# A change to a kernel

A Trainium2 kernel in raw Bass. Each change is traced through the code before it is run; then its result is given, and at the end why.

## The inputs

From the reference program:

~~~python
kernel_name = 'mk_conv_seq_d4_conv_nchw512_r2_53d69e'
~~~

The reference program's inputs, by name, type and shape:

~~~text
x: float32 [8, 256, 32, 32]
L0_conv_concepts: float32 [128, 32]
L0_conv_w_theta: float32 [32, 256]
L0_conv_w_phi: float32 [32, 256]
L0_conv_w_g: float32 [32, 256]
L0_conv_w_o: float32 [256, 32]
L0_conv_gamma_sa: float32 []
L0_conv_gamma_moca: float32 []
L1_conv_conv_w: float32 [10, 256]
L1_conv_conv_b: float32 [10]
L1_conv_lin1_w: float32 [40, 10]
L1_conv_lin2_w: float32 [10, 40]
L1_conv_gamma: float32 [1]
L2_conv_gn_scale: float32 [256]
L2_conv_gn_bias: float32 [256]
L2_conv_w_qkv: float32 [768, 256]
L2_conv_b_qkv: float32 [768]
L2_conv_w_proj: float32 [256, 256]
L2_conv_b_proj: float32 [256]
L3_conv_norm_w: float32 [256]
L3_conv_norm_b: float32 [256]
L3_conv_qkv_w: float32 [768, 256]
L3_conv_qkv_b: float32 [768]
L3_conv_proj_w: float32 [256, 256]
L3_conv_proj_b: float32 [256]
~~~

## The kernel

This version passes the check below. Parts that the changes do not touch are left out, as marked.

~~~python
from contextlib import ExitStack
import concourse.bass as bass
from concourse import mybir
B, C, N, P = 8, 256, 1024, 128
CT = C // P
HALF = 512
MT = N // P
D = 32
H = P // D
K = 10
STEPS = 2 * MT
EXPS = H * STEPS
BANKS = 3
POOL_TILES = (0, 1, 2, 4, 5)
POOL_SUMS = len(POOL_TILES) - 1
FIRST_SUMMED = 3
INVERT_AT = 2
SPREAD_AT = 5
NHEAD = C // D
EPS = 1e-5
QK_COLS = CT * 2 * 2 * P
V_COLS = CT * C
P_COLS = CT * C
W3_COLS = CT * 3 * C
PAIRS = 8
TOK = 8
QUARTER = N // 4
UNITS = 8
FRONT_UNITS = ((), (0, 1), (2,), (3,), (4,), (5,), (6, 7), ())
class Tally:
    def __init__(self, banks=BANKS):
        self.base, self.k, self.banks, self.first = 0, 0, banks, 0
    def add(self, n=1):
        self.k += n
        return self.base + self.k
    def now(self):
        return self.base + self.k
    def slot(self):
        return self.first + (self.k - 1) % self.banks
    def restart(self, banks, first=0):
        self.base, self.k, self.banks, self.first = self.base + self.k, 0, banks, first
    def enter(self, turn, per):
        self.start, self.per = self.base + self.k, per
        self.base, self.k = self.start + turn * per, 0
    def leave(self, turns):
        assert self.k == self.per
        self.base, self.k = self.start + turns * self.per, 0
def wait(eng, sem, value):
    if isinstance(value, int) and value <= 0:
        return
    eng.wait_ge(sem, value)
def wait_apart(eng, sem, value, passed):
    if isinstance(value, int) and value <= 0:
        return
    eng.wait_ge(sem, value)
    if not isinstance(value, int):
        eng.sem_inc(passed, 1)
DVE_SHARE = {"v": 7, "post": 6, "stats": 25, "gn": 6, "qk": 15, "max": 6, "spread": 6}
# ... lines 59 to 88 left out
AFTER = [("reread", 0), ("add", 0, 0), ("encode", 0), ("concepts", 0), ("add", 0, 1), ("softmax", 0),
# ... lines 90 to 92 left out
START = []
# ... lines 94 to 96 left out
def after_jobs():
    jobs = [[] for _ in range(STEPS)]
    jobs[2].append(("spread", -1))
    jobs[MT + SPREAD_AT].append(("spread", 0))
    for n, stage in enumerate(AFTER[:-H]):
        jobs[3 + n // 2].append(stage)
    return jobs
def first_jobs():
    maxima = [("max", h, t, half) for h in range(H) for t in range(MT) for half in range(2)]
    jobs = {("concepts", 1): [("stats",)], ("softmax", 1): [("gn", 0)], ("turn", 1): [("gn", 1)],
            ("add", 1, 0): [("qk", n // 2, n % 2, 0) for n in range(4)],
            ("add", 1, 1): [("v", 0), ("v", 1)]}
    for stage, n in ((("classes",), 4), (("norms",), 6), (("pool",), 2), (("hidden",), 3), (("gates",), 4),
                     (("regate",), 2), (("write", 0), 6), (("write", 1), 6), (("write", 2), 6),
                     (("write", 3), 6)):
        jobs[stage] = maxima[:n]
        maxima = maxima[n:]
    return jobs, maxima + [("qk", n // 2, n % 2, 1) for n in range(4)]
def program(nc, x, w_l0, w_o, concepts, concepts_t, gammas, conv_w, conv_wt, conv_b, lin1_t, lin2_t,
            qk_pack, v_pack, p_pack, w3_pack, b3_row, p3_pack, masks, consts, out):
    f32, f32r, bf16 = mybir.dt.float32, mybir.dt.float32r, mybir.dt.bfloat16
    ALU, ACT, AX = mybir.AluOpType, mybir.ActivationFunctionType, mybir.AxisListType
# ... lines 119 to 121 left out
    with ctx:
        def sb(name, shape, dt=f32):
            return ctx.enter_context(nc.sbuf_tensor(name, shape, dt))
        def sem(name):
            return ctx.enter_context(nc.semaphore(name))
        X = sb("X", [P, B, CT, N])
        QS = [sb(f"QS{i}", [3 * D + 2, H, N], f32r) for i in range(2)]
        KS = [sb(f"KS{i}", [3 * D + 2, H, N], f32r) for i in range(2)]
        HI = sb("HI", [P, 2, N], f32r)
        LO = sb("LO", [P, 2, N], f32r)
        VT = [sb(f"VT{i}", [P, MT, P]) for i in range(2)]
        PR = sb("PR", [P, 4, 2 * HALF])
        ACC = sb("ACC", [P, 2, 2 * HALF])
        OHU = [sb(f"OHU{i}", [P, 2, HALF]) for i in range(2)]
        OH = [[OHU[i][:, h, :] for h in range(2)] for i in range(2)]
        RC = sb("RC", [P, HALF])
        R16 = sb("R16", [P, HALF // D])
        MX = sb("MX", [P, H, MT, 2])
        NM = sb("NM", [P, H, MT])
        NMH = sb("NMH", [P, H, MT], f32r)
        NML = sb("NML", [P, H, MT], f32r)
        ONES = sb("ONES", [P, P])
        XIN, XRES, XN = X[:, 0], X[:, 1], X[:, 2]
        WREG = X[:, 3].rearrange("p t n -> p (t n)")
        WREG2 = X[:, 4].rearrange("p t n -> p (t n)")
        WREG3 = X[:, 6].rearrange("p t n -> p (t n)")
        WQK_ALL = WREG[:, 0:QK_COLS + 8]
        WQK = WQK_ALL[:, 0:QK_COLS].rearrange("p (t u w c) -> p t u w c", t=CT, u=2, w=2)
        BQK = WQK_ALL[:, QK_COLS:QK_COLS + 4].rearrange("p (u w) -> p u w", u=2)
        GNS = WQK_ALL[:, QK_COLS + 4:QK_COLS + 6]
        GNB = WQK_ALL[:, QK_COLS + 6:QK_COLS + 8]
        V_AT = QK_COLS + P
        WV_ALL = WREG[:, V_AT:V_AT + V_COLS + C]
        WV = WV_ALL[:, 0:V_COLS].rearrange("p (t c) -> p t c", t=CT)
        BV = WV_ALL[:, V_COLS:V_COLS + C]
        WP_ALL = WREG2[:, 0:P_COLS + CT]
        WP = WP_ALL[:, 0:P_COLS].rearrange("p (t c) -> p t c", t=CT)
        BP = WP_ALL[:, P_COLS:P_COLS + CT]
# ... lines 160 to 167 left out
        TWO = slice(3 * D, 3 * D + 2)
        B3 = WREG2[TWO, P_COLS + 8:P_COLS + 8 + C]
        MASKS = WREG2[0:TOK, P_COLS + 8 + C:P_COLS + 8 + C + P + 64]
        DEEP = [PR[:, n, :] for n in range(4)] + [X[:, b, n, :] for b in (5, 7) for n in range(2)]
        def exps(i, s, pair):
            return DEEP[(2 * s + pair) % (4 if i is None else 8)]
        QD = [X[:, 3].rearrange("p t n -> p (t n)").rearrange("p (n h) -> p n h", h=NHEAD),
              X[:, 5].rearrange("p t n -> p (t n)").rearrange("p (n h) -> p n h", h=NHEAD)]
        KD = [HI.rearrange("p a n -> p (a n)").bitcast(f32).rearrange("p (g n) -> p g n", g=NHEAD),
              X[:, 7].rearrange("p t n -> p (t n)").rearrange("p (g n) -> p g n", g=NHEAD)]
        LOV = LO.rearrange("p a n -> p (a n)").bitcast(f32).rearrange("p (i c) -> p i c", c=C)
        VTV = [VT[n].rearrange("p m c -> p (m c)").rearrange("p (i c) -> p i c", c=C) for n in range(2)]
        VC = [[LOV[:, i, :] for i in range(MT)], [VTV[i // 4][:, i % 4, :] for i in range(MT)]]
        PV = [PR[:, 2 * n:2 * n + 2, :].rearrange("p a q -> p (a q)") for n in range(2)]
        M3 = sb("M3", [P, PAIRS * 4])
        R3 = sb("R3", [P, 2, PAIRS * 4])
        OT = ACC[:, :, :]
        MA = sb("MA", [TOK, P], bf16)
        MB = sb("MB", [TOK, HALF], bf16)
        ONE2 = KS[0][:, 0, 0:P]
        BZ = KS[0][:, 0, P:P + C]
        BN6 = sb("BN6", [P, CT, 2, 6])
        MV = sb("MV", [P, CT, 2])
        MG = sb("MG", [P, CT])
        DEV = sb("DEV", [P, CT])
        S2 = sb("S2", [P, CT])
        VE = sb("VE", [P, CT])
        RSTD = sb("RSTD", [P, CT])
        GA = sb("GA", [P, CT])
        GT = sb("GT", [P, CT])
        GB = sb("GB", [P, CT])
        MHALF = sb("MHALF", [P, CT])
        CST = sb("CST", [P, 4 * P + H])
        IDENT, GROUP, BLOCK, BMASK = (CST[:, 0:P], CST[:, P:2 * P], CST[:, 2 * P:3 * P], CST[:, 3 * P:3 * P + H])
        SPREAD = CST[:, 3 * P + H:4 * P + H]
        WL0 = sb("WL0", [P, CT, 3 * D])
        WO = sb("WO", [P, H, C])
        CON = sb("CON", [P, D])
        CONT = sb("CONT", [P, H, P])
        GAM = sb("GAM", [P, 3])
        CW = sb("CW", [P, C])
        CW3 = sb("CW3", [P, C])
        CWT = sb("CWT", [P, CT, D])
        CB = sb("CB", [P, 1])
        L1T = sb("L1T", [P, 4 * K])
        L2T = sb("L2T", [4 * K, D])
        ZB = sb("ZB", [P, P])
        RW = sb("RW", [P, 1])
        RWS = sb("RWS", [P, 1])
        WORK = [(HI.rearrange("p a n -> p (a n)").bitcast(f32), LO.rearrange("p a n -> p (a n)").bitcast(f32)),
                (PR[:, 0:2, :].rearrange("p a n -> p (a n)"), PR[:, 2:4, :].rearrange("p a n -> p (a n)"))]
        LATC = [OHU[g].rearrange("p h q -> p (h q)") for g in range(2)]
        LAT = [VT[g].rearrange("p t c -> p (t c)") for g in range(2)]
        ENC = sb("ENC", [P, HALF])
        E = [WORK[g][0].rearrange("p (j q) -> p j q", q=P) for g in range(2)]
        PT = [WORK[g][1].rearrange("p (j q) -> p j q", q=HALF) for g in range(2)]
        OM = [WORK[g][0][:, 0:N] for g in range(2)]
        SQ = [WORK[g][0][:, N:2 * N] for g in range(2)]
        NRM = [WORK[g][1][:, 0:N] for g in range(2)]
        NRI = [WORK[g][1][:, N:2 * N] for g in range(2)]
        PRB = LAT
        CW4 = [LATC[g].rearrange("p (j c) -> p j c", j=H) for g in range(2)]
        CM4 = sb("CM4", [P, 4, H])
        CS = sb("CS", [P, 4 * H])
        CR = sb("CR", [P, 4 * H])
        POOLED = sb("POOLED", [P, 1])
        PM = sb("PM", [P, H])
        HID = sb("HID", [4 * K, H])
        ZE = sb("ZE", [P, 1])
        RG = sb("RG", [P, 1])
        S4 = ctx.enter_context(nc.psum_tensor("S4", [P, 4, HALF], f32))
        RB = ctx.enter_context(nc.psum_tensor("RB", [P, 2, HALF], f32))
        AV = ctx.enter_context(nc.psum_tensor("AV", [P, HALF], f32))
        SUM = ctx.enter_context(nc.psum_tensor("SUM", [P, HALF], f32))
        ST = S4[:, 0:BANKS, :]
        RING = [S4[:, BANKS, :], RB[:, 0, :], RB[:, 1, :]]
        FRONT = RB[:, 0, :]
        CP = [SUM[:, C * n:C * n + C].rearrange("p (r j g) -> p r j g", r=PAIRS, j=4) for n in range(2)]
        O3 = [ENC[:, C * n:C * n + C] for n in range(2)]
        B3N = CW3[TWO, :]
        SC = [WO[:, n, :].rearrange("p (r j g) -> p r j g", r=PAIRS, j=4) for n in range(2)]
        PTK = WO[:, 2:4, :].rearrange("p s (h j g) -> p s h j g", h=NHEAD, j=4)
        x_in = [sem(f"x_in{b}") for b in range(2)]
        w_first = sem("w_first")
        cst_in = sem("cst_in")
        w_in = sem("w_in")
        zeroed = sem("zeroed")
        scaled = sem("scaled")
# ... lines 256 to 296 left out
        v_full3 = sem("v_full3")
        v_kept3 = sem("v_kept3")
        s_full3 = sem("s_full3")
        s_used3 = sem("s_used3")
        s_ready3 = sem("s_ready3")
        e_done3 = sem("e_done3")
        p_ready3 = sem("p_ready3")
        p_in3 = sem("p_in3")
        pv_pool3 = sem("pv_pool3")
        o_ready3 = sem("o_ready3")
        tr_done3 = sem("tr_done3")
        ot_done3 = sem("ot_done3")
        block = ctx.enter_context(nc.Block())
        def iteration(i, window, tallies, turns=None):
            u = 2 * i + 2
            last = isinstance(i, int) and i == B - 1
            first = isinstance(i, int) and i == 0
            window(u, 0, window_jobs(post=not first, prep=not last, gn=not last), i)
            window(u + 1, 1, window_jobs(prep=not last, nxt=not last, gn=last), i)
        RING_PER = 2 + 2 + 4 + 2 + 4 + 64 + 2 + 2 + 4 + 64
        TURNS = B - 2
        TILES = MT * B
        P_DMAS = 2 * PAIRS
        def tokens(n):
            i = n % MT
            first = QUARTER * (i % 4) + P * (i // 4)
            return slice(first, first + P)
        def super_tile(ap, st):
            return ap.rearrange("p (j u) -> p j u", u=QUARTER)[:, :, P * st:P * st + P]
        def front_bank(b, unit):
            return S4[:, unit % 4, :] if b == 0 else FRONT
        def quarters(ap):
            return ap.rearrange("p (j u) -> p j u", u=P)
        @block.sync
        def _(sp):
            def load(dst, src, s):
                sp.dma_start(dst, src).then_inc(s, 16)
            def stacks(u, par):
                wait_apart(sp, stage_ready, u + 1, passed)
                wait(sp, st_full, EXPS * (u - 1))
                for h in range(H):
                    rows = slice(D * h, D * h + D)
                    for j, (q, k) in enumerate(((HI, HI), (LO, HI), (HI, LO))):
                        load(QS[par][D * j:D * j + D, h, :].bitcast(f32), q[rows, 0, :].bitcast(f32), stk[h])
                        load(KS[par][D * j:D * j + D, h, :].bitcast(f32), k[rows, 1, :].bitcast(f32), stk[h])
            def rows(u, par):
                for h in range(H):
                    wait(sp, negmax_ready, H * u + h + 1)
                    for r, src in ((3 * D, NMH), (3 * D + 1, NML)):
                        load(QS[par][r:r + 1, h, :].rearrange("o (p t) -> o p t", t=MT).bitcast(f32),
                             src[:, h, :].bitcast(f32), rows_in[h])
# ... lines 348 to 352 left out
            load(CON[:, :], concepts, w_in)
            sp.wait_ge(zeroed, 1)
            load(CWT[:, :, 0:K], conv_wt.rearrange("(t p) o -> p t o", p=P), w_in)
            load(L2T[:, 0:K], lin2_t, w_in)
# ... lines 357 to 368 left out
            for g in range(2):
                sp.wait_ge(x_final, g + 1)
                for b in range(H * g, H * g + H):
                    load(out_d[b], X[:, b], x_out)
                if g == 0:
                    sp.wait_ge(x_out, 16 * H)
                    load(XIN, out_d[0], xin_in)
                    load(WQK_ALL, qk_pack, wqk_in)
# ... lines 377 to 379 left out
            def sp_iteration(i):
                u = 2 * i + 2
                first, last = isinstance(i, int) and i == 0, isinstance(i, int) and i == B - 1
                wait_apart(sp, xn_ready, CT * (i + 1), passed)
                load(XIN, out_d[(i + 1) % B] if isinstance(i, int) else out_d[bass.ds(i + 1, 1)][0], xin_in)
                stacks(u + 1, 1)
                if first:
                    sp.wait_ge(x_out, 16 * B)
                    load(WP_ALL, p_pack, wp_in)
                    load(P3_ALL, p3_pack, w3_in)
# ... lines 390 to 392 left out
                if not first:
                    wait_apart(sp, y_ready, i, passed)
                    load(out_d[i - 1] if isinstance(i, int) else out_d[bass.ds(i - 1, 1)][0], XRES, y_out)
                rows(u + 1, 1)
                if not last:
                    stacks(u + 2, 0)
                wait_apart(sp, y_out, 16 * i, passed)
                load(XRES, out_d[i] if isinstance(i, int) else out_d[bass.ds(i, 1)][0], xres_in)
                if not last:
                    rows(u + 2, 0)
            sp_iteration(0)
            with sp.Fori(1, B - 1) as i:
                sp_iteration(i)
            sp_iteration(B - 1)
            sp.wait_ge(y_ready, B)
            load(out_d[B - 1], XRES, y_out)
            sp.wait_ge(y_out, 16 * B)
            load(XRES, out_d[0], xres_in)
            def next_xin(b):
                sp.wait_ge(xn_ready, CT * (B + b))
                load(XIN, out_d[b], xin_in)
            def share(b, st):
                S = 2 * b + st
                sp.wait_ge(p_ready3, S + 1)
                if b > 0:
                    sp.wait_ge(pv_pool3, MT * (b - 1) + 4 * st + 4)
                for g in range(PAIRS):
                    cg, pair = g // PAIRS, g % PAIRS
                    load(PTK[TOK * g:TOK * g + TOK, st].rearrange("t h j g -> t (h j g)"),
                         SC[st][64 * cg:64 * cg + 64, pair].rearrange("p j g -> p (j g)"), p_in3)
            def store(b):
                sp.wait_ge(y_ready, B + b + 1)
                load(out_d[b], XRES, y_out)
                if b < B - 1:
                    sp.wait_ge(y_out, 16 * (B + b + 1))
                    load(XRES, out_d[b + 1], xres_in)
            next_xin(1)
# ... lines 430 to 436 left out
            store(B - 1)
            sp.wait_ge(y_out, 16 * 2 * B)
        @block.tensor
        def _(pe):
# ... lines 441 to 443 left out
            def bank():
                wait(pe, ring_free, ring.add() - ring.banks)
                return RING[ring.slot()]
            def all_read():
                wait(pe, ring_free, ring.now())
            def qk_l0(g, which, half):
                dst = bank()
                for t in range(CT):
                    for j in range(H):
                        last = mm(dst[D * j:D * j + D, :], WL0[:, t, D * which:D * which + D],
                                  X[:, H * g + j, t, HALF * half:HALF * half + HALF],
                                  start=(t == 0), stop=(t == CT - 1))
                last.then_inc(ring_full, 1)
            def v_l0(g, part):
                qk_l0(g, 2, part)
                all_read()
                dst = bank()
                for m in range(4):
                    last = nc.tensor.transpose(dst[:, P * m:P * m + P], ENC[:, P * m:P * m + P], IDENT)
                last.then_inc(ring_full, 1)
            def max_scores(u, par, h, t, half):
                if t == 0 and half == 0:
                    wait(pe, stk[h], 96 * (u + 1))
                mm(bank(), QS[par][0:3 * D, h, t:N:MT], KS[par][0:3 * D, h, HALF * half:HALF * half + HALF],
                   start=True, stop=True).then_inc(ring_full, 1)
            def scores(u, par, s, heads):
                half, mt = s // MT, s % MT
                for h in heads:
                    if s == 0:
                        wait(pe, rows_in[h], 2 * 16 * (u + 1))
                    if s == 0 and h == 0:
                        wait(pe, exp_done, EXPS * u)
                    else:
                        wait(pe, exp_done, EXPS * u + H * s + h + 1 - BANKS)
                    mm(ST[:, (H * s + h) % BANKS, :], KS[par][:, h, P * mt:P * mt + P],
                       QS[par][:, h, HALF * half:HALF * half + HALF],
                       start=True, stop=True).then_inc(st_full, 1)
            def values(u, par, s, i):
                half, mt = s // MT, s % MT
                if mt == 0:
                    wait(pe, half_kept, 2 * (2 * u + half))
                    wait(pe, v_ready, 2 * (u + 1))
                wait(pe, exp_done, EXPS * u + H * s + H)
                for h in range(H):
                    last = mm(AV[D * h:D * h + D, :], VT[par][:, mt, D * h:D * h + D],
                              exps(i, s, h // 2)[:, HALF * (h % 2):HALF * (h % 2) + HALF],
                              start=(mt == 0), stop=(mt == MT - 1))
                if mt in POOL_TILES:
                    last.then_inc(av_done, 1)
# ... lines 493 to 506 left out
            def v_product(u, part, batch, unit):
                dst = bank()
                if part == 0:
                    pe.wait_ge(wv_in, 16)
                for m in range(4):
                    mt = 4 * part + m
                    for t in range(CT):
                        last = mm(dst[:, P * m:P * m + P], XN[:, t, P * mt:P * mt + P],
                                  WV[:, t, P * unit:P * unit + P], start=(t == 0), stop=(t == CT - 1))
                last.then_inc(ring_full, 1)
            def qk_product(which, half, batch, unit):
                dst = bank()
                if which == 0 and half == 0:
                    pe.wait_ge(wqk_in, 16)
                    wait(pe, xn_ready, CT * (batch + 1))
                for t in range(CT):
                    last = mm(dst, WQK[:, t, unit, which, :], XN[:, t, HALF * half:HALF * half + HALF],
                              start=(t == 0), stop=(t == CT - 1))
                last.then_inc(ring_full, 1)
            def group_sums(k, batch):
                dst = bank()
                wait(pe, gn_ready, 2 * batch + k + 1)
                mm(dst[:, 0:CT], GROUP, MV[:, :, 0] if k == 0 else S2[:, :],
                   start=True, stop=True).then_inc(ring_full, 1)
            def output_product(o, half, batch):
                dst = bank()
                if o == 0 and half == 0:
                    pe.wait_ge(wp_in, 16)
                    wait(pe, norm_done, 2 * (2 * batch + 4))
                for t in range(CT):
                    last = mm(dst, WP[:, t, P * o:P * o + P], OH[t][half],
                              start=(t == 0), stop=(t == CT - 1))
                last.then_inc(ring_full, 1)
            def spread(n):
                wait(pe, inverse_in, 16 * (n + 1))
                mm(bank(), SPREAD, RC[:, :], start=True, stop=True).then_inc(ring_full, 1)
# ... lines 543 to 645 left out
            def prepare(jobs):
                for job in jobs:
                    if job[0] == "gn":
                        group_sums(job[1], 0)
                    elif job[0] == "qk":
                        qk_product(job[1], job[2], 0, job[3])
                    elif job[0] == "v":
                        v_product(2, job[1], 0, 0)
                    elif job[0] == "max":
                        max_scores(2, 0, *job[1:])
# ... lines 656 to 692 left out
            def front_qk(b, unit):
# ... lines 694 to 696 left out
                dst = front_bank(b, unit)
                wait(pe, qk_kept3, 2 * (UNITS * b + unit - (3 if b == 0 else 0)))
                for h in (2 * pair, 2 * pair + 1):
                    for t in range(CT):
# ... lines 701 to 706 left out
            def front_v(b, i):
                n = MT * b + i
                wait(pe, v_kept3, n - (n % 2 if b == 0 else 0))
                wait(pe, ot_done3, n - MT - 4)
                if i == 0:
                    pe.wait_ge(xn_ready, CT * (B + b + 1))
                dst = AV[:, C * (n % 2):C * (n % 2) + C]
                for t in range(CT):
                    mm(dst, XN[:, t, tokens(n)], W3[:, t, 2 * C:3 * C], start=(t == 0), stop=False)
                mm(dst, ONE2, BZ, start=False, stop=True).then_inc(v_full3, 1)
# ... lines 717 to 731 left out
            def transpose3(n):
                pe.wait_ge(o_ready3, n + 1)
                wait(pe, ot_done3, n)
                pe.wait_ge(v_kept3, min(TILES, n + MT + 5))
                for t in range(CT):
                    last = nc.tensor.transpose(AV[:, P * t:P * t + P],
                                               O3[n % 2][:, P * t:P * t + P], IDENT)
                last.then_inc(tr_done3, 1)
            def project3(b, st, o):
                pe.wait_ge(ot_done3, MT * b + 4 * st + 4)
                dst = bank()
                for t in range(CT):
                    last = mm(quarters(dst), WP3[:, t, P * o:P * o + P], super_tile(OT[:, t, :], st),
                              start=(t == 0), stop=(t == CT - 1))
                last.then_inc(ring_full, 1)
# ... lines 747 to 785 left out
        def _(act):
            cs = Tally()
            def keep_half(u, par, half):
                wait(act, half_done, 2 * u + half + 1)
                wait(act, norm_done, 2 * u + half)
                nc.scalar.activation(RC[:, :], SUM[:, :], ACT.Copy).then_inc(half_kept, 1)
                nc.scalar.activation(OH[par][half], AV[:, :], ACT.Copy).then_inc(half_kept, 1)
                wait(act, half_kept, 2 * (2 * u + half) + 1)
                act.dma_start(R16[:, :],
                              RC[0:P:D, :].rearrange("h (p c) -> h p c", p=D)).then_inc(sums_in, 16)
            def return_inverse(n):
                wait(act, inverted, n + 1)
                act.dma_start(RC[0:P:D, :].rearrange("h (p c) -> h p c", p=D),
                              R16[:, :]).then_inc(inverse_in, 16)
            def window(u, par, jobs, i, trail=True):
                for s in range(STEPS):
                    for h in range(H):
                        pair, one = h // 2, h % 2
                        wait(act, st_full, EXPS * u + H * s + h + 1)
                        if one == 0:
                            prior = s - (2 if i is None else 4)
                            wait(act, av_done, STEPS * u + prior + 1)
                            if prior % MT in POOL_TILES:
                                wait(act, pool_used, 2 * POOL_SUMS * (2 * u + prior // MT)
                                     + 2 * max(POOL_TILES.index(prior % MT) - 1, 0) + pair + 1)
                        nc.scalar.activation(exps(i, s, pair)[:, HALF * one:HALF * one + HALF],
# ... lines 812 to 825 left out
            def after(g, stage):
                if stage[0] == "concepts":
                    act.wait_ge(cs_ready, cs.add())
                    nc.scalar.activation(E[g], E[g], ACT.Exp).then_inc(act_done, 1)
                elif stage[0] == "norms":
                    act.wait_ge(cs_ready, cs.add())
                    nc.scalar.activation(NRM[g], NRM[g], ACT.Sqrt).then_inc(act_done, 1)
                elif stage[0] == "gates":
                    act.wait_ge(cs_ready, cs.add())
                    nc.scalar.activation(ZE[:, :], ZE[:, :], ACT.Sigmoid).then_inc(act_done, 1)
            def apply3(batch):
                wait(act, pool_gn, 4 * (batch + 1))
                for t in range(CT):
                    nc.scalar.activation(XN[:, t], XIN[:, t], ACT.Identity, bias=GB[:, t:t + 1],
                                         scale=GA[:, t:t + 1]).then_inc(xn_ready, 1)
            act.wait_ge(cs_ready, cs.add())
            nc.scalar.activation(RWS[:, :], RW[:, :], ACT.Sqrt).then_inc(act_done, 1)
            window(0, 0, None, None, trail=False)
# ... lines 844 to 854 left out
            def keep_qk(b, unit):
                which, pair = unit // 4, unit % 4
                act.wait_ge(qk_full3, UNITS * b + unit + 1)
                for h in (2 * pair, 2 * pair + 1):
                    src = front_bank(b, unit)[:, QUARTER * (h % 2):QUARTER * (h % 2) + QUARTER]
                    dst = QD[b % 2][:, :, h] if which == 0 else KD[b % 2][:, h, :]
                    nc.scalar.activation(dst, src, ACT.Identity,
                                         bias=BQK3[:, NHEAD * which + h:NHEAD * which + h + 1]
                                         ).then_inc(qk_kept3, 1)
            def keep_v(b, i):
                n = MT * b + i
                act.wait_ge(v_full3, n + 1 + (1 - n % 2 if b == 0 else 0))
                wait(act, pv_pool3, n - 2 * MT + 1)
                nc.scalar.activation(VC[b % 2][i], AV[:, C * (n % 2):C * (n % 2) + C],
                                     ACT.Copy).then_inc(v_kept3, 1)
            def exp3(b, st):
                act.wait_ge(s_ready3, 2 * b + st + 1)
                nc.scalar.activation(CP[st], CP[st], ACT.Exp,
                                     scale=float(D) ** -0.5).then_inc(e_done3, 1)
            def share(b, st):
                act.wait_ge(p_ready3, 2 * b + st + 1)
                if b > 0:
                    act.wait_ge(pv_pool3, MT * (b - 1) + 4 * st + 4)
                for g in range(PAIRS, 2 * PAIRS):
                    pair = g - PAIRS
                    act.dma_start(PTK[TOK * g:TOK * g + TOK, st].rearrange("t h j g -> t (h j g)"),
                                  SC[st][64:P, pair].rearrange("p j g -> p (j g)")).then_inc(p_in3, 16)
            def keep_o(n):
                act.wait_ge(tr_done3, n + 1)
                nc.scalar.activation(OT[:, :, tokens(n)],
                                     AV[:, 0:C].rearrange("p (t q) -> p t q", t=CT),
                                     ACT.Copy).then_inc(ot_done3, 1)
            keep_half(2 * B + 1, 1, 1)
            for unit in range(4):
                keep_qk(0, unit)
            return_inverse(2 * (2 * B + 1) + 1)
            for unit in range(4, UNITS):
                keep_qk(0, unit)
            for i in range(MT):
                keep_v(0, i)
                if i == 3:
                    exp3(0, 0)
            apply3(B + 1)
            for b in range(B + 1):
                for k in range(MT):
                    n = MT * b + k - 5
                    if b < B and k in (0, 5):
                        share(b, k // 4)
                    if b < B and k == 4:
                        exp3(b, 1)
                    if 0 <= n < TILES:
                        keep_o(n)
                    if b < B - 1:
                        for unit in FRONT_UNITS[k]:
                            keep_qk(b + 1, unit)
                        keep_v(b + 1, k)
                if b < B - 2:
                    apply3(B + b + 2)
                if b < B - 1:
                    exp3(b + 1, 0)
        @block.gpsimd
        def _(pool):
            gn = Tally()
            def norm_factors(batch, scale, bias):
                wait(pool, var_ready, batch + 1)
                def link(ins):
                    ins.then_inc(pool_gn, 1)
                    wait_apart(pool, pool_gn, gn.add(), passed)
                link(nc.gpsimd.tensor_tensor(RSTD[:, :], VE[:, :], MHALF[:, :], ALU.pow))
                link(nc.gpsimd.tensor_tensor(GA[:, :], RSTD[:, :], scale, ALU.mult))
                link(nc.gpsimd.tensor_tensor(GT[:, :], MG[:, :], GA[:, :], ALU.mult))
                link(nc.gpsimd.tensor_tensor(GB[:, :], bias, GT[:, :], ALU.subtract))
            def norm_apply(batch):
                pool.wait_ge(wqk_in, 16)
                norm_factors(batch, GNS, GNB)
                for t in range(CT):
                    nc.gpsimd.tensor_scalar(XN[:, t], XIN[:, t], GA[:, t:t + 1], GB[:, t:t + 1],
                                            ALU.mult, ALU.add).then_inc(xn_ready, 1)
            def window(u, par, jobs, i):
                for s in range(STEPS):
# ... lines 935 to 962 left out
                iteration(i, window, None)
                gn.leave(TURNS)
            iteration(B - 1, window, None)
            def products(n):
                b, i = n // MT, n % MT
                st, j = i // 4, i % 4
                pool.wait_ge(p_in3, 16 * P_DMAS * (2 * b + st + 1))
                pool.wait_ge(v_kept3, n + 1)
                wait(pool, o_ready3, n - 1)
                grid = [P, NHEAD, D, NHEAD]
                nc.gpsimd.tensor_tensor(
                    PV[n % 2].rearrange("p (h d g) -> p h d g", h=NHEAD, d=D),
                    PTK[:, st, :, j, :].unsqueeze(2).broadcast_to(grid),
                    VC[b % 2][i].rearrange("p (g d) -> p d g", d=D).unsqueeze(1).broadcast_to(grid),
                    ALU.mult).then_inc(pv_pool3, 1)
            norm_factors(B + 1, GNS3, GNB3)
            for b in range(B + 1):
                for k in range(MT):
                    n = MT * b + k - 3
                    if b < B - 2 and k == 5:
                        norm_factors(B + b + 2, GNS3, GNB3)
                    if 0 <= n < TILES:
                        products(n)
        @block.vector
        def _(dve):
# ... lines 988 to 990 left out
            def link(ins, alone=False):
                ins.then_inc(dve_step, 1)
                if alone:
                    wait_apart(dve, dve_step, steps.add(), passed)
                else:
                    dve.wait_ge(dve_step, steps.add())
            def bank():
                wait(dve, ring_full, ring.add())
                return RING[ring.slot()]
            def own():
                dve.wait_ge(ring_free, ring.now())
# ... lines 1002 to 1014 left out
            def keep_v(u, par, part, bias):
                src = bank()
                wait(dve, half_done, 2 * (u - 1))
                nc.vector.tensor_tensor(VT[par][:, 4 * part:4 * part + 4, :],
                                        src.rearrange("p (m c) -> p m c", c=P),
                                        bias.unsqueeze(1).broadcast_to([P, 4, P]),
                                        ALU.add).then_inc(ring_free, 1)
                own()
                dve.sem_inc(v_ready, 1)
            def keep_v_l0(u, part):
                nc.vector.tensor_copy(ENC[:, :], bank()).then_inc(ring_free, 1)
                keep_v(u, u, part, ZB[:, :])
            def row_max(u, par, h, t, half):
                nc.vector.tensor_reduce(out=MX[:, h, t, half:half + 1], in_=bank(), op=ALU.max,
                                        axis=AX.X).then_inc(ring_free, 1)
                if t == MT - 1 and half == 1:
                    own()
                    wait(dve, rows_in[h], 2 * 16 * u)
                    link(nc.vector.tensor_reduce(out=NM[:, h, :], in_=MX[:, h], op=ALU.max, axis=AX.X,
                                                 negate=True))
                    link(nc.vector.tensor_copy(NMH[:, h, :], NM[:, h, :]))
                    nc.vector.tensor_tensor(NML[:, h, :], NM[:, h, :], NMH[:, h, :].bitcast(f32),
                                            ALU.subtract).then_inc(negmax_ready, 1)
            def invert(n):
                wait(dve, half_kept, 2 * (n + 1))
                wait(dve, sums_in, 16 * (n + 1))
                nc.vector.reciprocal(R16[:, :], R16[:, :]).then_inc(inverted, 1)
            def normalise(par, half):
                nc.vector.tensor_tensor(OH[par][half], OH[par][half], bank(), ALU.mult).then_inc(ring_free, 1)
                own()
                dve.sem_inc(norm_done, 1)
            def statistics(batch):
                wait(dve, xin_in, 16 * (batch + 1))
                for t in range(CT):
                    for half in range(2):
                        last = nc.vector.bn_stats(BN6[:, t, half, :], XIN[:, t, HALF * half:HALF * half + HALF])
                link(last, alone=True)
                link(nc.vector.bn_aggr(MV[:, 0, :], BN6[:, 0]), alone=True)
                link(nc.vector.bn_aggr(MV[:, 1, :], BN6[:, 1]))
                dve.sem_inc(gn_ready, 1)
            def group_stats(k, batch):
                src = bank()
                if k == 0:
                    nc.vector.tensor_copy(MG[:, :], src[:, 0:CT]).then_inc(ring_free, 1)
                    own()
                    link(nc.vector.tensor_tensor(DEV[:, :], MV[:, :, 0], MG[:, :], ALU.subtract))
                    link(nc.vector.tensor_tensor(S2[:, :], DEV[:, :], DEV[:, :], ALU.mult))
                    link(nc.vector.tensor_tensor(S2[:, :], S2[:, :], MV[:, :, 1], ALU.add))
                    dve.sem_inc(gn_ready, 1)
                else:
                    nc.vector.tensor_scalar(VE[:, :], src[:, 0:CT], EPS, None, ALU.add).then_inc(ring_free, 1)
                    own()
                    dve.sem_inc(var_ready, 1)
            def residual(o, half, batch, bias):
                src = bank()
                cols = slice(HALF * half, HALF * half + HALF)
                if o == 0 and half == 0:
                    wait(dve, xres_in, 16 * (batch + 1))
                nc.vector.scalar_tensor_tensor(out=XRES[:, o, cols], in0=src, scalar=bias[:, o:o + 1],
                                               in1=XRES[:, o, cols], op0=ALU.add,
                                               op1=ALU.add).then_inc(ring_free, 1)
                if o == CT - 1 and half == 1:
                    own()
                    dve.sem_inc(y_ready, 1)
# ... lines 1079 to 1106 left out
            def reread(dst, src):
                link(nc.vector.transpose(dst.rearrange("p (a c) -> p a c", c=D),
                                         src.rearrange("p (l a) -> p a l", a=D)))
                dve.sem_inc(pe_ready, 1)
            def after(g, stage):
# ... lines 1112 to 1117 left out
                elif what == "add":
                    for j in range(H):
                        for t in range(CT):
                            xs = X[:, H * g + j, t, HALF * half:HALF * half + HALF]
                            nc.vector.scalar_tensor_tensor(out=xs, in0=bank(),
                                                           scalar=GAM[:, stage[1]:stage[1] + 1], in1=xs,
                                                           op0=ALU.mult, op1=ALU.add).then_inc(ring_free, 1)
                elif what == "encode":
                    nc.vector.tensor_copy(ENC[:, :], bank()).then_inc(ring_free, 1)
# ... lines 1127 to 1289 left out
            def step(ins):
                ins.then_inc(dve_step, 1)
                return steps.add()
            def centre(b, st):
                S, rows = 2 * b + st, CP[st].rearrange("p r j g -> p (r j) g")
                dve.wait_ge(s_full3, S + 1)
                scored = nc.vector.tensor_reduce(
                    out=CP[st].rearrange("p r j g -> p j r g"),
                    in_=S4[:, :, :].rearrange("p j (r g t) -> p j r g t", r=PAIRS, g=NHEAD),
                    op=ALU.max, axis=AX.X)
                scored.then_inc(s_used3, 1)
                dve.wait_ge(s_used3, S + 1)
                link(nc.vector.tensor_reduce(out=M3[:, :], in_=rows, op=ALU.max, axis=AX.X))
                nc.vector.tensor_tensor(rows, rows, M3[:, :].unsqueeze(2).broadcast_to([P, 4 * PAIRS, NHEAD]),
                                        ALU.subtract).then_inc(s_ready3, 1)
            def weigh(b, st):
                S, rows = 2 * b + st, CP[st].rearrange("p r j g -> p (r j) g")
                dve.wait_ge(e_done3, S + 1)
                wait(dve, p_in3, 16 * P_DMAS * (S - 1))
                link(nc.vector.tensor_reduce(out=R3[:, 0, :], in_=rows, op=ALU.add, axis=AX.X))
                link(nc.vector.reciprocal(R3[:, 1, :], R3[:, 0, :]))
                nc.vector.tensor_tensor(SC[st].rearrange("p r j g -> p (r j) g"), rows,
                                        R3[:, 1, :].unsqueeze(2).broadcast_to([P, 4 * PAIRS, NHEAD]),
                                        ALU.mult).then_inc(p_ready3, 1)
            def outputs(n):
                dve.wait_ge(pv_pool3, n + 1)
                wait(dve, tr_done3, n - 1)
                nc.vector.tensor_reduce(out=O3[n % 2], in_=PV[n % 2].rearrange("p (c g) -> p c g", g=NHEAD),
                                        op=ALU.add, axis=AX.X).then_inc(o_ready3, 1)
            def residual3(b, st, o):
                src = bank()
                if st == 0 and o == 0:
                    dve.wait_ge(xres_in, 16 * (B + b + 1))
                cols = super_tile(XRES[:, o, :], st)
                nc.vector.scalar_tensor_tensor(out=cols, in0=quarters(src), scalar=BP3[:, o:o + 1], in1=cols,
                                               op0=ALU.add, op1=ALU.add).then_inc(ring_free, 1)
                if st == 1 and o == CT - 1:
                    own()
                    dve.sem_inc(y_ready, 1)
            statistics(B + 1)
            centre(0, 0)
            group_stats(0, B + 1)
            group_stats(1, B + 1)
            weigh(0, 0)
            for b in range(B + 1):
                for k in range(MT):
                    n = MT * b + k - 4
                    if b > 0 and k in (2, 3, 6, 7):
                        residual3(b - 1, k // 4, 0 if k in (2, 6) else 1)
                    if b < B - 2 and k in (5, 6):
                        group_stats(k - 5, B + b + 2)
                    if b < B and k == 4:
                        centre(b, 1)
                    if 0 <= n < TILES:
                        outputs(n)
                    if b < B and k == 4:
                        weigh(b, 1)
                    if 0 < b < B and k == 0:
                        weigh(b, 0)
                    if b < B - 2 and k == 2:
                        statistics(B + b + 2)
                if b < B - 1:
                    centre(b + 1, 0)
def kernel(**inputs):
    import numpy as np
    import concourse.bacc as bacc
    from concourse.bass_utils import run_bass_kernel_spmd
    a = {k: np.asarray(v) for k, v in inputs.items()}
    def column(v):
        return v.reshape(CT, P).T
    def rows(w):
        return w.T.reshape(CT, P, C).transpose(1, 0, 2)
    def heads(v):
        return np.tile(v.reshape(NHEAD, D).T, (4, 1))
    def packs(wq, wk, wv, wp, bq, bk, bv, bp, scale, bias):
        qk = np.stack([rows(wq).reshape(P, CT, 2, P), rows(wk).reshape(P, CT, 2, P)], axis=3)
        bqk = np.stack([column(bq), column(bk)], axis=2)
        return (np.concatenate([qk.reshape(P, -1), bqk.reshape(P, -1), column(scale), column(bias)], axis=1),
                np.concatenate([rows(wv).reshape(P, -1), np.broadcast_to(bv[None], (P, C))], axis=1),
                np.concatenate([rows(wp).reshape(P, -1), column(bp)], axis=1))
    w2 = a["L2_conv_w_qkv"].reshape(C // D, 3, D, C)
# ... lines 1371 to 1379 left out
    arrays = {
# ... lines 1381 to 1400 left out
        "masks": np.concatenate([np.tile(np.repeat(np.eye(TOK), NHEAD, axis=1), (1, 2)),
                                 np.tile(-2.0 ** 100 * (1 - np.eye(TOK)), (1, NHEAD))],
# ... lines 1403 to 1407 left out
    for name, v in arrays.items():
        v = np.ascontiguousarray(v)
        fed[f"in_{name}"] = v
        args.append(nc.dram_tensor(f"in_{name}", v.shape, mybir.dt.from_np(v.dtype), kind="ExternalInput").ap())
    args.append(nc.dram_tensor("out_y", (B, C, N), mybir.dt.float32, kind="ExternalOutput").ap())
# ... lines 1413 to 1416 left out
~~~

## The check

Each version is built for the chip and then run in the instruction-level simulator with its race detector on. The run must end, and the outputs must be finite and agree with the reference within bounds. A version can fail by a data race, a semaphore race, a deadlock, NaN or inf, wrong values, a read of memory that it has not written, or a refusal by the build. The simulator fills memory that was never written with NaN and refuses most reads of bytes that still belong to an earlier tile.

## Change 1, to the kernel above

~~~diff
--- before.py
+++ after.py
@@ -26,6 +26,7 @@
 TOK = 8
 QUARTER = N // 4
 UNITS = 8
+POOL_HEADS = 7
 FRONT_UNITS = ((), (0, 1), (2,), (3,), (4,), (5,), (6, 7), ())
 class Tally:
     def __init__(self, banks=BANKS):
@@ -243,6 +244,8 @@
         RING = [S4[:, BANKS, :], RB[:, 0, :], RB[:, 1, :]]
         FRONT = RB[:, 0, :]
         CP = [SUM[:, C * n:C * n + C].rearrange("p (r j g) -> p r j g", r=PAIRS, j=4) for n in range(2)]
+        CPV = [SUM[:, C * n:C * n + (NHEAD - POOL_HEADS) * 4 * NHEAD].rearrange("p (h j g) -> p h j g", j=4, g=NHEAD)
+               for n in range(2)]
         O3 = [ENC[:, C * n:C * n + C] for n in range(2)]
         B3N = CW3[TWO, :]
         SC = [WO[:, n, :].rearrange("p (r j g) -> p r j g", r=PAIRS, j=4) for n in range(2)]
@@ -303,6 +306,8 @@
         p_ready3 = sem("p_ready3")
         p_in3 = sem("p_in3")
         pv_pool3 = sem("pv_pool3")
+        pv_dve3 = sem("pv_dve3")
+        p_kept3 = sem("p_kept3")
         o_ready3 = sem("o_ready3")
         tr_done3 = sem("tr_done3")
         ot_done3 = sem("ot_done3")
@@ -416,6 +421,7 @@
                 sp.wait_ge(p_ready3, S + 1)
                 if b > 0:
                     sp.wait_ge(pv_pool3, MT * (b - 1) + 4 * st + 4)
+                    sp.wait_ge(p_kept3, 2 * (b - 1) + st + 1)
                 for g in range(PAIRS):
                     cg, pair = g // PAIRS, g % PAIRS
                     load(PTK[TOK * g:TOK * g + TOK, st].rearrange("t h j g -> t (h j g)"),
@@ -865,6 +871,7 @@
                 n = MT * b + i
                 act.wait_ge(v_full3, n + 1 + (1 - n % 2 if b == 0 else 0))
                 wait(act, pv_pool3, n - 2 * MT + 1)
+                wait(act, pv_dve3, n - 2 * MT + 1)
                 nc.scalar.activation(VC[b % 2][i], AV[:, C * (n % 2):C * (n % 2) + C],
                                      ACT.Copy).then_inc(v_kept3, 1)
             def exp3(b, st):
@@ -875,10 +882,15 @@
                 act.wait_ge(p_ready3, 2 * b + st + 1)
                 if b > 0:
                     act.wait_ge(pv_pool3, MT * (b - 1) + 4 * st + 4)
+                    act.wait_ge(p_kept3, 2 * (b - 1) + st + 1)
                 for g in range(PAIRS, 2 * PAIRS):
                     pair = g - PAIRS
                     act.dma_start(PTK[TOK * g:TOK * g + TOK, st].rearrange("t h j g -> t (h j g)"),
                                   SC[st][64:P, pair].rearrange("p j g -> p (j g)")).then_inc(p_in3, 16)
+            def keep_p(b, st):
+                act.wait_ge(p_in3, 16 * P_DMAS * (2 * b + st + 1))
+                wait(act, pv_dve3, MT * b + 4 * st)
+                nc.scalar.activation(CPV[st], PTK[:, st, POOL_HEADS:NHEAD], ACT.Copy).then_inc(p_kept3, 1)
             def keep_o(n):
                 act.wait_ge(tr_done3, n + 1)
                 nc.scalar.activation(OT[:, :, tokens(n)],
@@ -898,10 +910,12 @@
             for b in range(B + 1):
                 for k in range(MT):
                     n = MT * b + k - 5
-                    if b < B and k in (0, 5):
+                    if b < B and k in (0, 4) and (b, k) != (0, 0):
+                        exp3(b, k // 4)
+                    if b < B and k in (0 if b == 0 else 1, 5):
                         share(b, k // 4)
-                    if b < B and k == 4:
-                        exp3(b, 1)
+                    if b < B and k in (3, 7):
+                        keep_p(b, k // 4)
                     if 0 <= n < TILES:
                         keep_o(n)
                     if b < B - 1:
@@ -910,8 +924,6 @@
                         keep_v(b + 1, k)
                 if b < B - 2:
                     apply3(B + b + 2)
-                if b < B - 1:
-                    exp3(b + 1, 0)
         @block.gpsimd
         def _(pool):
             gn = Tally()
@@ -969,10 +981,11 @@
                 pool.wait_ge(p_in3, 16 * P_DMAS * (2 * b + st + 1))
                 pool.wait_ge(v_kept3, n + 1)
                 wait(pool, o_ready3, n - 1)
-                grid = [P, NHEAD, D, NHEAD]
+                heads = slice(0, POOL_HEADS)
+                grid = [P, POOL_HEADS, D, NHEAD]
                 nc.gpsimd.tensor_tensor(
-                    PV[n % 2].rearrange("p (h d g) -> p h d g", h=NHEAD, d=D),
-                    PTK[:, st, :, j, :].unsqueeze(2).broadcast_to(grid),
+                    PV[n % 2].rearrange("p (h d g) -> p h d g", h=NHEAD, d=D)[:, heads],
+                    PTK[:, st, heads, j, :].unsqueeze(2).broadcast_to(grid),
                     VC[b % 2][i].rearrange("p (g d) -> p d g", d=D).unsqueeze(1).broadcast_to(grid),
                     ALU.mult).then_inc(pv_pool3, 1)
             norm_factors(B + 1, GNS3, GNB3)
@@ -1311,7 +1324,21 @@
                 nc.vector.tensor_tensor(SC[st].rearrange("p r j g -> p (r j) g"), rows,
                                         R3[:, 1, :].unsqueeze(2).broadcast_to([P, 4 * PAIRS, NHEAD]),
                                         ALU.mult).then_inc(p_ready3, 1)
+            def products(n):
+                b, i = n // MT, n % MT
+                st, j = i // 4, i % 4
+                dve.wait_ge(p_kept3, 2 * b + st + 1)
+                dve.wait_ge(v_kept3, n + 1)
+                wait(dve, o_ready3, n - 1)
+                heads = slice(POOL_HEADS, NHEAD)
+                grid = [P, NHEAD - POOL_HEADS, D, NHEAD]
+                nc.vector.tensor_tensor(
+                    PV[n % 2].rearrange("p (h d g) -> p h d g", h=NHEAD, d=D)[:, heads],
+                    CPV[st][:, :, j, :].unsqueeze(2).broadcast_to(grid),
+                    VC[b % 2][i].rearrange("p (g d) -> p d g", d=D).unsqueeze(1).broadcast_to(grid),
+                    ALU.mult).then_inc(pv_dve3, 1)
             def outputs(n):
+                dve.wait_ge(pv_dve3, n + 1)
                 dve.wait_ge(pv_pool3, n + 1)
                 wait(dve, tr_done3, n - 1)
                 nc.vector.tensor_reduce(out=O3[n % 2], in_=PV[n % 2].rearrange("p (c g) -> p c g", g=NHEAD),
@@ -1338,18 +1365,14 @@
                         residual3(b - 1, k // 4, 0 if k in (2, 6) else 1)
                     if b < B - 2 and k in (5, 6):
                         group_stats(k - 5, B + b + 2)
-                    if b < B and k == 4:
-                        centre(b, 1)
                     if 0 <= n < TILES:
+                        products(n)
                         outputs(n)
-                    if b < B and k == 4:
-                        weigh(b, 1)
-                    if 0 < b < B and k == 0:
-                        weigh(b, 0)
+                    if b < B and k in (0, 4) and (b, k) != (0, 0):
+                        centre(b, k // 4)
+                        weigh(b, k // 4)
                     if b < B - 2 and k == 2:
                         statistics(B + b + 2)
-                if b < B - 1:
-                    centre(b + 1, 0)
 def kernel(**inputs):
     import numpy as np
     import concourse.bacc as bacc
~~~

### Trace

1. The hunks, in order.
   - `POOL_HEADS = 7`.
   - `CPV`: a view of 1*4*8 = 32 columns at the start of each `CP[n]`, in bank `SUM`.
   - Semaphores `pv_dve3` and `p_kept3`.
   - SP `share`: an added wait on `p_kept3`.
   - ACT `keep_v`: an added wait on `pv_dve3`. ACT `share`: an added wait on `p_kept3`. New `keep_p` copies head 7 of `PTK` into `CPV`.
   - ACT loop: `exp3` moves to k = 0 and 4, `share(b, 0)` to k = 1 for b > 0, `keep_p` goes at k = 3 and 7, and the tail `exp3` goes.
   - Pool `products`: heads 0 to 6 only.
   - DVE: a new `products` for head 7, a new wait in `outputs`, and `centre`/`weigh` moved after `outputs` at k = 0 and 4, with the tail `centre` gone.

2. Shapes. `PTK` is [P, 2, 8, 4, 8], so `PTK[:, st, 7:8]` is [P, 1, 4, 8], the same as `CPV[st]`. DVE's grid is [P, 1, 32, 8]: `CPV[st][:, :, j, :].unsqueeze(2)` is [P, 1, 1, 8], and the `VC` view is [P, 32, 8] with a unit head. Pool's grid is [P, 7, 32, 8]. In `PV` the stride per head is 256, so Pool writes columns 0 to 1791 and DVE writes 1792 to 2047: disjoint and complete.

3. Engine rules. ACT writes fp32 to PSUM, which the Trainium skill's PSUM page allows. That page permits VectorE at most one tensor input from PSUM; DVE has `CPV` in PSUM and `VC` in SBUF. Pool touches only `PTK`, `VC` and `PV`, all SBUF. These operands are legal.

4. Does `CPV` overwrite live scores? `keep_p(b, st)` waits `p_in3` at 256*(2b+st+1). The transfers follow `p_ready3`, so `weigh(b, st)` has finished with `CP[st]`. For (0,0) the value is 256: eight SP and eight ACT transfers of 16. Could transfers of the next share fill that count early? `share(0, 1)` needs `weigh(0, 1)`, after DVE `products(0)`, which waits `p_kept3` >= 1. The next share therefore cannot start before `keep_p(0, 0)`. For (b,1) the next is `weigh(b+1, 0)`, behind `products(8b+4)` and its wait for 2b+2. Closed.

5. Does a later `centre` overwrite `CPV` too early? `CPV[0]` of b is read by products 8b to 8b+3, DVE trips (b,4) to (b,7); `centre(b+1, 0)` comes at (b+1,0). `CPV[1]` is read by 8b+4 to 8b+7, at (b+1,0) to (b+1,3); `centre(b+1, 1)` comes at (b+1,4). Each `outputs(n)` waits `pv_dve3` >= n+1 in between, so completion is awaited, not merely issue.

6. Bank conflict. Both halves of `CP` lie in one 2 KiB bank, and the PSUM page says that two engines on one bank and quadrant collide even at disjoint columns. Through `CP` and `CPV`, ACT touches it in `exp3` and `keep_p`, DVE in `centre`, `weigh` and now `products`.
   - `keep_p(b, 0)` waits `pv_dve3` >= 8b, so products through 8b-1 are complete; `weigh(b, 0)` is complete by step 4. DVE's next touch is `products(8b)`, which waits `p_kept3` >= 2b+1.
   - `keep_p(b, 1)` waits 8b+4; the next touch is `products(8b+4)`, which waits 2b+2.
   - `exp3` waits the `s_ready3` of the last `centre` instruction; `weigh` follows at once and waits `e_done3`, with no `products` between them.

   Middle trip b = 3: `keep_p(3, 0)` needs 24, `products(24)` needs `p_kept3` 7. The bank is handed over each time. Closed.

7. Reuse of SBUF. `PTK[:, st]`: both shares wait Pool's four products and `p_kept3` >= 2(b-1)+st+1, which covers ACT's read. `VC`: `keep_v` of n waits both counts at n-15, covering products(n-16). `PV[n % 2]`: DVE and Pool wait `o_ready3` >= n-1, so `outputs(n-2)` is done. `outputs(n)` waits both producers. Pool's `p_in3` wait cannot be met early either: the following share comes after an `outputs` that needs that Pool product. `SC[st]` keeps its wait for share S-2.

8. First and last trips. `exp3(0, 0)` remains in the prologue, `centre(0, 0)` and `weigh(0, 0)` too, and the new loops skip (0,0). Trips then give (0,1), (1,0), ..., (7,1): with (0,0), 16 in all. `share(0, 0)` stays at k = 0. At b = 8, products 60 to 63 run at k = 0 to 3 and need `p_kept3` 16, set by `keep_p(7, 1)`; that needs `pv_dve3` 60, from `products(59)` at DVE (7,7). Counts agree.

9. Does the moved `centre` form a cycle? At DVE (b,0), `products(8b-4)` needs `keep_p(b-1, 1)` at ACT (b-1,7), before `exp3(b, 0)` at ACT (b,0). `outputs(8b-4)` needs `tr_done3` 8b-5, so transpose 8b-6, which needs `keep_o(8b-7)` at ACT (b-1,6) and `v_kept3` 8b+7 from `keep_v(b, 6)`, also earlier. At (b,4), `outputs(8b)` needs transpose 8b-2, needing `keep_o(8b-3)` at ACT (b,2) and `keep_v(b+1, 2)`. Both precede `exp3(b, 1)`. No cycle here.

10. Can `keep_p` hold ACT forever? At ACT (b,3) it needs `products(8b-1)` on DVE, which follows `residual3(b-1, 0, 1)` and so `project3`. `project3` needs `ot_done3` 8b-4, from `keep_o(8b-5)` at ACT (b,0): earlier. However, `front_v(b+1, 3)` waits `ot_done3` >= 8b-1, from `keep_o(8b-2)`, which follows `keep_p(b, 0)`. A cycle would arise if PE put that `front_v` before `project3(b-1, 0, 1)`; k = 7 has the same form. PE's order is in left-out lines, so this is not settled. The printed waits alone contain no cycle.

11. Remaining waits. `keep_v(b+1, k)` needs `pv_dve3` 8b+k-7, a product four DVE trips earlier. The ring order of `residual3` and `group_stats` is unchanged. SP's loop of shares and stores is left out; its new `p_kept3` wait names an earlier share pair, which ACT supplies before its own matching share.

12. Weighing: no race or wrong index was found. The riskiest new access is ACT's write of `CPV` in the bank that DVE reads; `wait(act, pv_dve3, MT * b + 4 * st)` on one side and `dve.wait_ge(p_kept3, 2 * b + st + 1)` on the other close it. The remaining risk is a hang through PE's unseen order in step 10. The forecast is a pass.

Verdict before the run: it passes the check (chance of passing: 80 in 100).

### Result

The version passed the check.

## Why change 1 passed

A near version failed with a data race:

~~~text
PsumBankConflict: PSUM bank conflict (core 0): DVE WRITE(SUM) and the earlier Activation WRITE(SUM) both use PSUM bank 7, partitions 0-31, and nothing orders them: the earlier instruction is Activation instruction #1352 and engine DVE is only synchronized with Activation instructions through #1348.
Prior Instruction I-10438 : ACT Activation wait:S[p_in3]>=256 out=[dt.float32@SUM_set:[[512, 128], [1, 32]]] in=[dt.float32@WO_set+736:[[1024, 128], [1, 32]], 0, 1, 0] func=ActivationFunctionType.Copy  update:S[p_kept3]++1
[cut]
~~~

From that version to this one:

~~~diff
--- before.py
+++ after.py
@@ -911,8 +911,8 @@
                 for k in range(MT):
                     n = MT * b + k - 5
-                    if b < B and k in (0, 5):
+                    if b < B and k in (0, 4) and (b, k) != (0, 0):
+                        exp3(b, k // 4)
+                    if b < B and k in (0 if b == 0 else 1, 5):
                         share(b, k // 4)
-                    if b < B and k == 4:
-                        exp3(b, 1)
                     if b < B and k in (3, 7):
                         keep_p(b, k // 4)
@@ -925,6 +925,4 @@
                 if b < B - 2:
                     apply3(B + b + 2)
-                if b < B - 1:
-                    exp3(b + 1, 0)
         @block.gpsimd
         def _(pool):
@@ -1368,17 +1366,12 @@
                     if b < B - 2 and k in (5, 6):
                         group_stats(k - 5, B + b + 2)
-                    if b < B and k == 4:
-                        centre(b, 1)
                     if 0 <= n < TILES:
                         products(n)
                         outputs(n)
-                    if b < B and k == 4:
-                        weigh(b, 1)
-                    if 0 < b < B and k == 0:
-                        weigh(b, 0)
+                    if b < B and k in (0, 4) and (b, k) != (0, 0):
+                        centre(b, k // 4)
+                        weigh(b, k // 4)
                     if b < B - 2 and k == 2:
                         statistics(B + b + 2)
-                if b < B - 1:
-                    centre(b + 1, 0)
 def kernel(**inputs):
     import numpy as np
~~~

The risky place is PSUM bank `SUM`. `CP[0]`, `CP[1]` and the new `CPV` views all lie in it, and the PSUM page says two engines on one bank and quadrant collide whichever columns they touch.

In the passing version DVE enters the bank after `keep_p(b, st)` only behind its completion. At k = 4 the loop runs `products(n)` with n = 8b, which executes `dve.wait_ge(p_kept3, 2 * b + st + 1)`, and only then `centre(b, 1)` and `weigh(b, 1)`. At k = 0 of b+1, `products(8b+4)` waits for 2b+2 before `centre(b+1, 0)`. In the other direction `keep_p` waits `wait(act, pv_dve3, MT * b + 4 * st)`.

The near version ran `centre(b, 1)` before `products(n)`, and `centre(b + 1, 0)` at the end of the trip, before the next `products`. Its message shows the result: the ACT copy with `wait:S[p_in3]>=256` and `update:S[p_kept3]++1` is `keep_p(0, 0)`, and a DVE write to `SUM` was synchronized with ACT only through #1348, not #1352. The DVE instruction is cut off; it is likely the first reduction of `centre(0, 1)`, which waits only `s_full3`. Moving `centre` behind `products` supplies the missing wait.

On a chip. No chip run of this version is shown, and a pass in the simulator leaves that open.

The trace in hindsight. The forecast was right. Step 6 decided it, with step 5: `products` waits `p_kept3` before DVE next touches the bank.

Step 6 lists `centre` among the users and says "DVE's next touch is `products(8b)`"; the new loop order makes that true, since `products(n)` precedes `centre(b, 1)`. Recounted, `keep_p(3, 0)` needs 24 and `products(24)` needs 7, as written. Step 8's 16 score rounds and `p_kept3` 16 agree, and so does step 9's chain.

Step 10 rested on left-out PE lines; the run ended, so the doubted cycle with `front_v` did not arise. Step 11 rested partly on SP's left-out loop, which the completed run also settles in the simulator.

To carry over. When a change makes a further engine write into a PSUM bank and quadrant that another engine already uses, check for each next access by the other engine to that bank and quadrant, disjoint columns included, that it is ordered behind the write (here by a completion wait ahead of it in program order), and not only the reader of the new data.
